# A change to a kernel

A Trainium2 kernel in raw Bass. Each change is traced through the code before it is run; then its result is given, and at the end why.

## The reference

~~~python
import numpy as np
import jax
import jax.numpy as jnp
def _softmax(x, axis=-1):
    return jax.nn.softmax(x, axis=axis)
def _gelu(x):
    return jax.nn.gelu(x, approximate=True)
def _silu(x):
    return jax.nn.silu(x)
def _sigmoid(x):
    return jax.nn.sigmoid(x)
def _layernorm(x, axis=-1, eps=1e-05):
    m = jnp.mean(x, axis=axis, keepdims=True)
    v = jnp.var(x, axis=axis, keepdims=True)
    return (x - m) / jnp.sqrt(v + eps)
def _scatter_add(tgt, idx, src, axis=0):
    return tgt.at[idx].add(src)
def _segment_sum(src, seg, n):
    return jax.ops.segment_sum(src, seg, n)
kernel_name = 'mk_cond_resid_d1_seqx_r4_9cdeb0'
def setup_inputs(seed: int=0):
    np.random.seed(seed)
    _w = jnp.asarray
    def _rec_inputs():
        import jax
        import jax.numpy as jnp
        _rk = jax.random.key(seed)
        x = -0.0003929 + 0.9999 * jax.random.normal(jax.random.fold_in(_rk, 1), (64, 64, 256), jnp.float32)
        _lenS = 64 - jax.random.randint(jax.random.fold_in(_rk, 7), (64,), 0, max(1, 64 // 4) + 1, jnp.int32)
        _lenS2 = 64 - jax.random.randint(jax.random.fold_in(_rk, 8), (64,), 0, max(1, 64 // 4) + 1, jnp.int32)
        itok_B_0_63 = jax.random.randint(jax.random.fold_in(_rk, 11), (64,), 0, 64, jnp.int32)
        return (x, itok_B_0_63)
    x, itok_B_0_63 = _rec_inputs()
    def _L0_cond_setup():
        import jax, jax.numpy as jnp
        import numpy as np
        NUM_CATEGORIES = 64
        INPUT_DIM = 256
        HIDDEN_DIM = 256
        B = 64
        S = 64
        key = jax.random.key(seed)
        kx, kc, kw = jax.random.split(key, 3)
        x = jax.random.normal(kx, (B, S, INPUT_DIM), dtype=jnp.float32)
        cat_ids = jax.random.randint(kc, (B,), 0, NUM_CATEGORIES, dtype=jnp.int32)
        W = 0.02 * jax.random.normal(kw, (NUM_CATEGORIES, INPUT_DIM, HIDDEN_DIM), dtype=jnp.float32)
        b = jnp.zeros((NUM_CATEGORIES, HIDDEN_DIM), dtype=jnp.float32)
        return {'x': x, 'cat_ids': cat_ids, 'W': W, 'b': b}
    _L0_cond_all = _L0_cond_setup()
    _L0_cond_in = {k: v for k, v in _L0_cond_all.items() if k in ('W', 'b')}
    del _L0_cond_all
    return {'x': x, 'itok_B_0_63': itok_B_0_63, 'L0_cond_W': _L0_cond_in['W'], 'L0_cond_b': _L0_cond_in['b']}
def reference(x, itok_B_0_63, L0_cond_W, L0_cond_b):
    import jax
    import jax.numpy as jnp
    def _L0_cond_ref(x, cat_ids, W, b):
        import jax, jax.numpy as jnp
        import numpy as np
        NUM_CATEGORIES = 64
        INPUT_DIM = 256
        HIDDEN_DIM = 256
        B = 64
        S = 64
        selected_W = W[cat_ids]
        selected_b = b[cat_ids]
        out = jnp.einsum('bsd,bdh->bsh', x, selected_W) + selected_b[:, None, :]
        return out
    x = x + _L0_cond_ref(x, itok_B_0_63, L0_cond_W, L0_cond_b)
    return x
_drawn_inputs = setup_inputs
def setup_inputs(seed=0):
    import zlib
    import numpy as np
    out = dict(_drawn_inputs(seed))
    spreads = {'L0_cond_b': (0.0, 0.1)}
    factors = {}
    for name, (base, spread) in spreads.items():
        noise = np.random.default_rng([zlib.crc32(name.encode()), seed]).standard_normal(out[name].shape)
        drawn = base * np.exp(spread * noise) if base else spread * noise
        out[name] = jnp.asarray(drawn.astype(out[name].dtype))
    for name, factor in factors.items():
        out[name] = (out[name] * factor).astype(out[name].dtype)
    return out
~~~

## The kernel

This version passes the check below.

~~~python
import concourse.bass as bass
from concourse import mybir
from contextlib import ExitStack
def conditional_residual(nc, x, cat_ids, w, bias, out):
    f32, bf16, i32 = mybir.dt.float32, mybir.dt.bfloat16, mybir.dt.int32
    ALU = mybir.AluOpType
    ACT = mybir.ActivationFunctionType
    P = 128
    B, S, D = x.shape
    C, _, H = w.shape
    E = D // P
    PAIR = P // S
    TILES = 2
    G = PAIR * TILES
    GROUPS = B // G
    RING = 4
    PASSES = GROUPS // RING
    SLOTS = 2
    IN_FLIGHT = 9
    OUTS = 3 * RING
    EARLY = (GROUPS - OUTS) // (PASSES - 2)
    PARTS = 3
    BAND = 32
    BANDS = B // BAND
    x_dram = x.rearrange("(g t b) s d -> g (b s) t d", t=TILES, b=PAIR)
    out_dram = out.rearrange("(n b) s d -> (b s) n d", b=PAIR)
    w_dram = w.rearrange("c (p e) h -> c p (e h)", e=E)
    with ExitStack() as ctx:
        def sb(name, shape, dt):
            return ctx.enter_context(nc.sbuf_tensor(name, shape, dt))
        def ps(name, shape, dt):
            return ctx.enter_context(nc.psum_tensor(name, shape, dt))
        def sem(name):
            return ctx.enter_context(nc.semaphore(name))
        w_sb = sb("w_sb", [P, C * E * H], f32)
        w_ring = sb("w_ring", [P, RING, G, E, H], f32)
        x_sb = sb("x_sb", [P, RING, TILES, D], f32)
        xt_sb = sb("xt_sb", [P, SLOTS, TILES, E, P], f32)
        out_sb = sb("out_sb", [P, OUTS * TILES * H], f32)
        ids_all = sb("ids_all", [C, B], i32)
        ids_col = sb("ids_col", [B, 1], i32)
        first_row = sb("first_row", [1, B], i32)
        after = sb("after", [B, B], f32)
        earlier = sb("earlier", [B, B], f32)
        repeats = sb("repeats", [B, B], bf16)
        ones_col = sb("ones_col", [B, 1], bf16)
        category = sb("category", [C, 1], f32)
        off_diagonal = sb("off_diagonal", [P, P], f32)
        ident = sb("ident", [P, P], f32)
        table = sb("table", [C, H], f32)
        has_category = sb("has_category", [C, BANDS, PARTS, BAND], f32)
        rest = out_sb[0:PARTS * BAND, -2 * BANDS * H:-BANDS * H].rearrange("p (n h) -> p n h", n=BANDS)
        low = out_sb[0:PARTS * BAND, -BANDS * H:].rearrange("p (n h) -> p n h", n=BANDS)
        mid = sb("mid", [PARTS * BAND, BANDS, H], bf16)
        bias_parts = sb("bias_parts", [PARTS * BAND, BANDS, H], bf16)
        off_band = sb("off_band", [PARTS * BAND, BAND], f32)
        own_rows = sb("own_rows", [PARTS * BAND, BAND, S], bf16)
        xt_ps = [ps(f"xt_ps{n}", [P, TILES, E, P], f32) for n in range(SLOTS)]
        out_ps = [ps(f"out_ps{n}", [P, TILES, H], f32) for n in range(RING)]
        side_ps = [ps(f"side_ps{n}", [P, 512], f32) for n in range(BANDS)]
        count_ps = side_ps[1][0:1, 0:B]
        gather_ps = [bank[0:PARTS * BAND, 0:H] for bank in side_ps]
        ids_loaded = sem("ids_loaded")
        ids_col_loaded = sem("ids_col_loaded")
        table_loaded = sem("table_loaded")
        after_made = sem("after_made")
        off_diagonal_made = sem("off_diagonal_made")
        off_band_made = sem("off_band_made")
        category_made = sem("category_made")
        earlier_made = sem("earlier_made")
        ident_made = sem("ident_made")
        own_rows_made = sem("own_rows_made")
        repeats_made = sem("repeats_made")
        counted = sem("counted")
        first_made = sem("first_made")
        has_category_made = sem("has_category_made")
        bias_gathered = sem("bias_gathered")
        split_step = sem("split_step")
        bias_split = sem("bias_split")
        x_loaded = [sem(f"x_loaded{k}") for k in range(RING)]
        w_loaded = [sem(f"w_loaded{n}") for n in range(RING * G)]
        w_copied = [sem("w_copied_by_act"), sem("w_copied_by_dve")]
        transposed = sem("transposed")
        xt_ready = sem("xt_ready")
        multiplied = sem("multiplied")
        added = sem("added")
        early_stored = sem("early_stored")
        late_stored = sem("late_stored")
        block = ctx.enter_context(nc.Block())
        def passes(eng, *stages):
            def one(i, is_first, is_last):
                for k in range(RING):
                    for ahead, do in stages:
                        over, at = divmod(k + ahead, RING)
                        if not (is_last and over):
                            do(i + over, at, is_first and not over, is_last)
            for ahead, do in stages:
                for k in range(ahead):
                    do(0, k, True, False)
            one(0, True, False)
            with eng.Fori(1, PASSES - 1) as i:
                one(i, False, False)
            one(PASSES - 1, False, True)
        def values(eng, row, start, n, top):
            return nc.values_load_multi_w_load_instructions(
                row[0:1, bass.ds(start, n)], engines=[eng.engine], min_val=0, max_val=top,
                skip_runtime_bounds_check_because="category numbers are below C by the reference's contract")[1]
        def result(i, k):
            return results(i * RING + k, TILES)
        def results(m, n):
            return out_sb[:, bass.ds((m % (OUTS * TILES // n)) * (n * H), n * H)].rearrange("p (t h) -> p t h", h=H)
        def store(eng, m, n, done):
            eng.dma_start(out_dram[:, bass.ds(m * n, n), :], results(m, n)).then_inc(done, 16)
        def last_ps(t):
            return out_ps[RING - 1][:, t, :] if t < TILES - 1 else side_ps[0][:, 0:H]
        def slot(cat):
            return w_sb[:, bass.ds(cat * (E * H), E * H)]
        def copy_weights(eng, copy, mine, i, k, first):
            if first and k == 0:
                eng.wait_ge(ids_loaded, 16)
            cats = values(eng, ids_all, (i * RING + k) * G, G, C - 1)
            if not first:
                eng.wait_ge(multiplied, (i - 1) * RING + k + 1)
            for n in range(G):
                eng.wait_ge(w_loaded[k * G + n], 16 * (i + 1))
                if n % 2 == mine:
                    copy(w_ring[:, k, n].rearrange("p e h -> p (e h)"), slot(cats[n])).then_inc(w_copied[mine], 1)
        @block.sync
        def _(sp):
            ids_dram = cat_ids.rearrange("(o b) -> o b", o=1)
            sp.dma_start(ids_all[:, :], ids_dram.to_broadcast([C, B])).then_inc(ids_loaded, 16)
            def load_weights(i, n, cat, **cond):
                over, at = divmod(n - IN_FLIGHT, RING * G)
                if over == 0:
                    sp.wait_ge(w_loaded[at], 16 * (i + 1))
                elif not isinstance(i, int):
                    sp.wait_ge(w_loaded[at], 16 * i)
                sp.dma_start(slot(cat), w_dram[bass.ds(cat, 1)].rearrange("c p f -> (c p) f"), **cond).then_inc(w_loaded[n], 16)
            cats = values(sp, ids_dram, 0, G, C - 1)
            load_weights(0, 0, cats[0])
            for n in range(1, G):
                is_new = cats[n] != cats[0]
                for m in range(1, n):
                    is_new = is_new * (cats[n] != cats[m])
                load_weights(0, n, cats[n], cond=is_new)
            sp.wait_ge(ids_loaded, 16)
            cats = values(sp, ids_all, 0, RING * G, C - 1)
            sp.wait_ge(first_made, 1)
            firsts = values(sp, first_row, 0, RING * G, 1)
            for n in range(G, RING * G):
                load_weights(0, n, cats[n], cond=firsts[n])
            with sp.Fori(1, PASSES) as i:
                cats = values(sp, ids_all, i * (RING * G), RING * G, C - 1)
                firsts = values(sp, first_row, i * (RING * G), RING * G, 1)
                for n in range(RING * G):
                    load_weights(i, n, cats[n], cond=firsts[n])
            with sp.Fori((GROUPS - OUTS) // 2, GROUPS // 2 - 1) as m:
                sp.wait_ge(added, m * 2 + 2)
                store(sp, m, 2 * TILES, late_stored)
            sp.wait_ge(added, GROUPS - 1)
            store(sp, GROUPS - 2, TILES, late_stored)
            for t in range(TILES):
                sp.wait_ge(added, GROUPS + t)
                store(sp, (GROUPS - 1) * TILES + t, 1, late_stored)
            sp.wait_ge(late_stored, 16 * (OUTS // 2 - 1 + 1 + TILES))
        @block.scalar
        def _(act):
            act.dma_start(x_sb[:, 0], x_dram[0]).then_inc(x_loaded[0], 16)
            act.dma_start(x_sb[:, 1], x_dram[1]).then_inc(x_loaded[1], 16)
            def copy(dst, src):
                return nc.scalar.activation(dst, src, ACT.Copy)
            def copy_transposes(i, k, first, last):
                act.wait_ge(transposed, i * RING + k + 1)
                if not (first and k < SLOTS):
                    act.wait_ge(multiplied, i * RING + k - SLOTS + 1)
                copy(xt_sb[:, k % SLOTS], xt_ps[k % SLOTS][:]).then_inc(xt_ready, 1)
            def copy_own(i, k, first, last):
                if first and k + 2 < RING:
                    act.dma_start(x_sb[:, k + 2], x_dram[k + 2]).then_inc(x_loaded[k + 2], 16)
                copy_weights(act, copy, 0, i, k, first)
            def transfers(i, k, first, last):
                g = i * RING + k
                if not (first and k == 0) and not (last and k > 0):
                    act.wait_ge(added, g)
                    at = (k + RING - 1) % RING
                    act.dma_start(x_sb[:, at], x_dram[bass.ds(g + RING - 1, 1)].rearrange("g p t d -> (g p) t d")).then_inc(x_loaded[at], 16)
                if not first and not last and (k + 1) % (RING // EARLY) == 0:
                    store(act, (i - 1) * EARLY + k // (RING // EARLY), TILES, early_stored)
            passes(act, (1, copy_transposes), (0, transfers), (2, copy_own))
            act.wait_ge(early_stored, 16 * (GROUPS - OUTS))
        @block.gpsimd
        def _(pool):
            def count(out, columns, step, multiplier):
                return nc.gpsimd.iota(out, pattern=[[step, columns]], base=0, channel_multiplier=multiplier,
                                      allow_small_or_imprecise_dtypes=True)
            count(off_diagonal[:], P, -1, 1).then_inc(off_diagonal_made, 1)
            count(after[:], B, 1, -1).then_inc(after_made, 1)
            pool.dma_start(ids_col[:, :], cat_ids.rearrange("(b o) -> b o", o=1)).then_inc(ids_col_loaded, 16)
            count(category[:], 1, 0, 1).then_inc(category_made, 1)
            for part in range(PARTS):
                if part == 0:
                    pool.wait_ge(category_made, 1)
                else:
                    pool.wait_ge(off_band_made, part)
                count(off_band[part * BAND:(part + 1) * BAND, :], BAND, -1, 1).then_inc(off_band_made, 1)
            pool.dma_start(table[:, :], bias).then_inc(table_loaded, 16)
        @block.vector
        def _(dve):
            nc.vector.memset(ones_col[:], 1.0)
            dve.wait_ge(off_diagonal_made, 1)
            nc.vector.tensor_scalar(ident[:], off_diagonal[:], 0.0, None, ALU.is_equal).then_inc(ident_made, 1)
            dve.wait_ge(after_made, 1)
            nc.vector.tensor_scalar(earlier[:], after[:], 0.0, None, ALU.is_gt).then_inc(earlier_made, 1)
            dve.wait_ge(off_band_made, PARTS)
            nc.vector.tensor_scalar(own_rows[:], off_band[:].unsqueeze(2).to_broadcast([PARTS * BAND, BAND, S]),
                                    0.0, None, ALU.is_equal).then_inc(own_rows_made, 1)
            dve.wait_ge(earlier_made, 1)
            dve.wait_ge(ids_loaded, 16)
            dve.wait_ge(ids_col_loaded, 16)
            nc.vector.scalar_tensor_tensor(out=repeats[:], in0=ids_all[0:B, :], scalar=ids_col[:, 0:1], in1=earlier[:],
                                           op0=ALU.is_equal, op1=ALU.mult).then_inc(repeats_made, 1)
            dve.wait_ge(category_made, 1)
            def mark_categories(n):
                ids = ids_all[:, n * BAND:(n + 1) * BAND].unsqueeze(1).to_broadcast([C, PARTS, BAND])
                nc.vector.tensor_scalar(has_category[:, n], ids, category[:, 0:1], None, ALU.is_equal).then_inc(has_category_made, 1)
            mark_categories(0)
            dve.wait_ge(counted, 1)
            nc.vector.tensor_scalar(first_row[:], count_ps, 0.0, None, ALU.is_equal).then_inc(first_made, 1)
            for n in range(1, BANDS):
                mark_categories(n)
            def split_bias(n):
                step = 4 * n
                parts = bias_parts[:, n]
                dve.wait_ge(bias_gathered, n + 1)
                nc.vector.tensor_copy(parts, gather_ps[n]).then_inc(split_step, 1)
                dve.wait_ge(split_step, step + 1)
                nc.vector.tensor_tensor(rest[:, n], gather_ps[n], parts, ALU.subtract).then_inc(split_step, 1)
                dve.wait_ge(split_step, step + 2)
                nc.vector.tensor_copy(mid[:, n], rest[:, n]).then_inc(split_step, 1)
                dve.wait_ge(split_step, step + 3)
                nc.vector.tensor_tensor(low[:, n], rest[:, n], mid[:, n], ALU.subtract).then_inc(split_step, 1)
                nc.vector.tensor_copy(parts[BAND:2 * BAND], mid[BAND:2 * BAND, n])
                dve.wait_ge(split_step, step + 4)
                nc.vector.tensor_copy(parts[2 * BAND:3 * BAND], low[2 * BAND:3 * BAND, n]).then_inc(bias_split, 1)
            def copy_own(i, k, first, last):
                copy_weights(dve, nc.vector.tensor_copy, 1, i, k, first)
                if first and k < BANDS:
                    split_bias(k)
            def add_x(i, k, first, last):
                dve.wait_ge(multiplied, i * RING + k + 1)
                if last:
                    dve.wait_ge(early_stored, 16 * (GROUPS - OUTS))
                if last and k == RING - 1:
                    for t in range(TILES):
                        dve.wait_ge(multiplied, GROUPS + t)
                        nc.vector.tensor_tensor(result(i, k)[:, t], last_ps(t), x_sb[:, k, t], ALU.add).then_inc(added, 1)
                else:
                    nc.vector.tensor_tensor(result(i, k), out_ps[k][:], x_sb[:, k], ALU.add).then_inc(added, 1)
            passes(dve, (1, copy_own), (0, add_x))
        @block.tensor
        def _(pe):
            def gather_bias():
                pe.wait_ge(table_loaded, 16)
                for n in range(BANDS):
                    pe.wait_ge(has_category_made, n + 1)
                    if n == 1:
                        pe.wait_ge(first_made, 1)
                    nc.tensor.matmul(gather_ps[n], has_category[:, n].rearrange("c p b -> c (p b)"), table[:],
                                     start=True, stop=True).then_inc(bias_gathered, 1)
            def transpose_x(i, k, first, last):
                g = i * RING + k
                pe.wait_ge(x_loaded[k], 16 * (i + 1))
                if not (first and k < SLOTS):
                    pe.wait_ge(xt_ready, g - SLOTS + 1)
                for t in range(TILES):
                    for e in range(E):
                        last = nc.tensor.transpose(xt_ps[k % SLOTS][:, t, e, :], x_sb[:, k, t, e::E], ident[:])
                last.then_inc(transposed, 1)
                if first and k == 0:
                    gather_bias()
            def products(i, k, first, last):
                g = i * RING + k
                if not first:
                    pe.wait_ge(added, (i - 1) * RING + k + 1)
                pe.wait_ge(xt_ready, g + 1)
                def matrices(t, tile_ps, new_bank):
                    for half in range(2):
                        pe.wait_ge(w_copied[half], g * TILES + t + 1)
                    for e in range(E):
                        for b in range(PAIR):
                            nc.tensor.matmul(tile_ps[b * S:(b + 1) * S], xt_sb[:, k % SLOTS, t, e, b * S:(b + 1) * S],
                                             w_ring[:, k, t * PAIR + b, e, :],
                                             start=(new_bank and e == 0), stop=False, skip_group_check=True)
                def own_bias(t, tile_ps):
                    tile = g * TILES + t
                    band, at = tile // (BAND // PAIR), tile % (BAND // PAIR)
                    return nc.tensor.matmul(tile_ps, own_rows[:, bass.ds(at * PAIR, PAIR), :], bias_parts[:, band, :],
                                            start=False, stop=True, skip_group_check=True)
                if last and k == RING - 1:
                    for t in range(TILES):
                        matrices(t, last_ps(t), True)
                        own_bias(t, last_ps(t)).then_inc(multiplied, 1)
                    return
                for t in range(TILES):
                    matrices(t, out_ps[k][:, t, :], t == 0)
                if first and k == 0:
                    pe.wait_ge(own_rows_made, 1)
                    pe.wait_ge(bias_split, 1)
                if first and k == RING - 1:
                    pe.wait_ge(bias_split, BANDS)
                for t in range(TILES):
                    done = own_bias(t, out_ps[k][:, t, :])
                done.then_inc(multiplied, 1)
            pe.wait_ge(repeats_made, 1)
            nc.tensor.matmul(count_ps, ones_col[:], repeats[:], start=True, stop=True).then_inc(counted, 1)
            pe.wait_ge(ident_made, 1)
            passes(pe, (1, transpose_x), (0, products))
_INS = ["x", "itok_B_0_63", "L0_cond_W", "L0_cond_b"]
def kernel(**inputs):
    import numpy as np
    import concourse.bacc as bacc
    from concourse import mybir as mb
    from concourse.bass_utils import run_bass_kernel_spmd
    nc = bacc.Bacc("TRN2", target_bir_lowering=False, num_devices=1)
    arrays, args = {}, []
    for name in _INS:
        a = np.ascontiguousarray(inputs[name])
        arrays[f"in_{name}"] = a
        args.append(nc.dram_tensor(f"in_{name}", a.shape, mb.dt.from_np(a.dtype), kind="ExternalInput").ap())
    shape, dtype = inputs["x"].shape, np.dtype("float32")
    out = nc.dram_tensor("out", shape, mb.dt.from_np(dtype), kind="ExternalOutput").ap()
    conditional_residual(nc, *args, out)
    return run_bass_kernel_spmd(nc, [arrays], core_ids=[0]).results[0]["out"]
~~~

## The check

Each version is built for the chip and then run in the instruction-level simulator with its race detector on. The run must end, and the outputs must be finite and agree with the reference within bounds. A version can fail by a data race, a semaphore race, a deadlock, NaN or inf, wrong values, a read of memory that it has not written, or a refusal by the build. The simulator fills memory that was never written with NaN and refuses most reads of bytes that still belong to an earlier tile.

## Change 1, to the kernel above

~~~diff
--- before.py
+++ after.py
@@ -9,22 +9,23 @@
     B, S, D = x.shape
     C, _, H = w.shape
     E = D // P
-    PAIR = P // S
-    TILES = 2
-    G = PAIR * TILES
+    J = 2
+    G = P * J // S
+    M = P // G
     GROUPS = B // G
-    RING = 4
-    PASSES = GROUPS // RING
-    SLOTS = 2
-    IN_FLIGHT = 9
-    OUTS = 3 * RING
-    EARLY = (GROUPS - OUTS) // (PASSES - 2)
+    PAIRS = GROUPS // 2
+    W_RING = 3
+    XT_RING = 3
+    OUT_BANKS = 6
+    IN_FLIGHT = 12
     PARTS = 3
     BAND = 32
     BANDS = B // BAND
-    x_dram = x.rearrange("(g t b) s d -> g (b s) t d", t=TILES, b=PAIR)
-    out_dram = out.rearrange("(n b) s d -> (b s) n d", b=PAIR)
-    w_dram = w.rearrange("c (p e) h -> c p (e h)", e=E)
+    MATRIX = E * H
+    ABSENT = C * D * H
+    TOP = 189
+    x_dram = x.rearrange("(g b) (s j) d -> (b s) g (j d)", b=G, j=J)
+    out_dram = out.rearrange("(g b) (s j) d -> (b s) g (j d)", b=G, j=J)
     with ExitStack() as ctx:
         def sb(name, shape, dt):
             return ctx.enter_context(nc.sbuf_tensor(name, shape, dt))
@@ -32,170 +33,148 @@
             return ctx.enter_context(nc.psum_tensor(name, shape, dt))
         def sem(name):
             return ctx.enter_context(nc.semaphore(name))
-        w_sb = sb("w_sb", [P, C * E * H], f32)
-        w_ring = sb("w_ring", [P, RING, G, E, H], f32)
-        x_sb = sb("x_sb", [P, RING, TILES, D], f32)
-        xt_sb = sb("xt_sb", [P, SLOTS, TILES, E, P], f32)
-        out_sb = sb("out_sb", [P, OUTS * TILES * H], f32)
+        w_sb = sb("w_sb", [P, B * MATRIX], f32)
+        w_ring = sb("w_ring", [P, W_RING, G, E, H], f32)
+        x_sb = sb("x_sb", [P, GROUPS, J, D], f32)
+        xt_sb = sb("xt_sb", [P, XT_RING, 2, J, E, P], f32)
         ids_all = sb("ids_all", [C, B], i32)
         ids_col = sb("ids_col", [B, 1], i32)
-        first_row = sb("first_row", [1, B], i32)
         after = sb("after", [B, B], f32)
-        earlier = sb("earlier", [B, B], f32)
-        repeats = sb("repeats", [B, B], bf16)
-        ones_col = sb("ones_col", [B, 1], bf16)
+        not_before = sb("not_before", [B, B], f32)
+        same = sb("same", [B, B], bf16)
+        exponent = sb("exponent", [B, 1], i32)
+        weight = sb("weight", [B, 1], i32)
+        counters = sb("counters", [B, 33], bf16)
+        base_row = sb("base_row", [1, B], f32)
+        source_row = sb("source_row", [1, B], i32)
+        first_exponent = sb("first_exponent", [33, B], i32)
+        slot_row = sb("slot_row", [33, 2, B // 2], i32)
         category = sb("category", [C, 1], f32)
         off_diagonal = sb("off_diagonal", [P, P], f32)
         ident = sb("ident", [P, P], f32)
         table = sb("table", [C, H], f32)
         has_category = sb("has_category", [C, BANDS, PARTS, BAND], f32)
-        rest = out_sb[0:PARTS * BAND, -2 * BANDS * H:-BANDS * H].rearrange("p (n h) -> p n h", n=BANDS)
-        low = out_sb[0:PARTS * BAND, -BANDS * H:].rearrange("p (n h) -> p n h", n=BANDS)
+        rest = w_ring[0:PARTS * BAND, W_RING - 1, 1]
+        low = w_ring[0:PARTS * BAND, W_RING - 1, 3]
         mid = sb("mid", [PARTS * BAND, BANDS, H], bf16)
         bias_parts = sb("bias_parts", [PARTS * BAND, BANDS, H], bf16)
         off_band = sb("off_band", [PARTS * BAND, BAND], f32)
-        own_rows = sb("own_rows", [PARTS * BAND, BAND, S], bf16)
-        xt_ps = [ps(f"xt_ps{n}", [P, TILES, E, P], f32) for n in range(SLOTS)]
-        out_ps = [ps(f"out_ps{n}", [P, TILES, H], f32) for n in range(RING)]
-        side_ps = [ps(f"side_ps{n}", [P, 512], f32) for n in range(BANDS)]
-        count_ps = side_ps[1][0:1, 0:B]
-        gather_ps = [bank[0:PARTS * BAND, 0:H] for bank in side_ps]
+        own_rows = sb("own_rows", [PARTS * BAND, BAND, M], bf16)
+        xt_ps = ps("xt_ps", [P, 2, J, E, P], f32)
+        out_ps = [ps(f"out_ps{n}", [P, J, H], f32) for n in range(OUT_BANKS)]
+        count_ps = out_ps[3]
+        gather_ps = [out_ps[4 + n][0:PARTS * BAND, 0, :] for n in range(BANDS)]
         ids_loaded = sem("ids_loaded")
         ids_col_loaded = sem("ids_col_loaded")
         table_loaded = sem("table_loaded")
         after_made = sem("after_made")
+        exponent_made = sem("exponent_made")
         off_diagonal_made = sem("off_diagonal_made")
+        category_made = sem("category_made")
         off_band_made = sem("off_band_made")
-        category_made = sem("category_made")
-        earlier_made = sem("earlier_made")
+        counters_step = sem("counters_step")
+        not_before_made = sem("not_before_made")
         ident_made = sem("ident_made")
+        base_made = sem("base_made")
+        same_made = sem("same_made")
+        counted = sem("counted")
+        source_made = sem("source_made")
+        first_read = sem("first_read")
+        slots_made = sem("slots_made")
         own_rows_made = sem("own_rows_made")
-        repeats_made = sem("repeats_made")
-        counted = sem("counted")
-        first_made = sem("first_made")
         has_category_made = sem("has_category_made")
         bias_gathered = sem("bias_gathered")
         split_step = sem("split_step")
         bias_split = sem("bias_split")
-        x_loaded = [sem(f"x_loaded{k}") for k in range(RING)]
-        w_loaded = [sem(f"w_loaded{n}") for n in range(RING * G)]
+        x_loaded = [sem(f"x_loaded{m}") for m in range(PAIRS)]
+        w_loaded = [sem(f"w_loaded{n}") for n in range(B)]
         w_copied = [sem("w_copied_by_act"), sem("w_copied_by_dve")]
         transposed = sem("transposed")
         xt_ready = sem("xt_ready")
         multiplied = sem("multiplied")
         added = sem("added")
-        early_stored = sem("early_stored")
-        late_stored = sem("late_stored")
+        stored = sem("stored")
         block = ctx.enter_context(nc.Block())
-        def passes(eng, *stages):
-            def one(i, is_first, is_last):
-                for k in range(RING):
-                    for ahead, do in stages:
-                        over, at = divmod(k + ahead, RING)
-                        if not (is_last and over):
-                            do(i + over, at, is_first and not over, is_last)
-            for ahead, do in stages:
-                for k in range(ahead):
-                    do(0, k, True, False)
-            one(0, True, False)
-            with eng.Fori(1, PASSES - 1) as i:
-                one(i, False, False)
-            one(PASSES - 1, False, True)
-        def values(eng, row, start, n, top):
+        def values(eng, row, top):
             return nc.values_load_multi_w_load_instructions(
-                row[0:1, bass.ds(start, n)], engines=[eng.engine], min_val=0, max_val=top,
-                skip_runtime_bounds_check_because="category numbers are below C by the reference's contract")[1]
-        def result(i, k):
-            return results(i * RING + k, TILES)
-        def results(m, n):
-            return out_sb[:, bass.ds((m % (OUTS * TILES // n)) * (n * H), n * H)].rearrange("p (t h) -> p t h", h=H)
-        def store(eng, m, n, done):
-            eng.dma_start(out_dram[:, bass.ds(m * n, n), :], results(m, n)).then_inc(done, 16)
-        def last_ps(t):
-            return out_ps[RING - 1][:, t, :] if t < TILES - 1 else side_ps[0][:, 0:H]
-        def slot(cat):
-            return w_sb[:, bass.ds(cat * (E * H), E * H)]
-        def copy_weights(eng, copy, mine, i, k, first):
-            if first and k == 0:
-                eng.wait_ge(ids_loaded, 16)
-            cats = values(eng, ids_all, (i * RING + k) * G, G, C - 1)
-            if not first:
-                eng.wait_ge(multiplied, (i - 1) * RING + k + 1)
-            for n in range(G):
-                eng.wait_ge(w_loaded[k * G + n], 16 * (i + 1))
-                if n % 2 == mine:
-                    copy(w_ring[:, k, n].rearrange("p e h -> p (e h)"), slot(cats[n])).then_inc(w_copied[mine], 1)
+                row, engines=[eng.engine], min_val=0, max_val=top,
+                skip_runtime_bounds_check_because="made on the chip from category numbers, which are below C")[1]
+        def slot(at):
+            return w_sb[:, bass.ds(at, MATRIX)]
+        def load_x(eng, m):
+            eng.dma_start(x_sb[:, 2 * m:2 * m + 2].rearrange("p g j d -> p g (j d)"),
+                          x_dram[:, 2 * m:2 * m + 2]).then_inc(x_loaded[m], 16)
+        def rows_ps(g, j):
+            bank = g if g < GROUPS - 1 else g + j
+            return out_ps[bank % OUT_BANKS][:, j]
+        def copy_weights(eng, copy, mine, g):
+            if g == 0:
+                eng.wait_ge(slots_made, 1)
+            slots = values(eng, slot_row[32:33, mine, 2 * g:2 * g + 2], (B - 1) * MATRIX)
+            if g >= W_RING:
+                eng.wait_ge(multiplied, g - W_RING + 1)
+            for b in range(G):
+                eng.wait_ge(w_loaded[g * G + b], 16)
+                if b % 2 == mine:
+                    copy(w_ring[:, g % W_RING, b].rearrange("p e h -> p (e h)"), slot(slots[b // 2])).then_inc(w_copied[mine], 1)
         @block.sync
         def _(sp):
-            ids_dram = cat_ids.rearrange("(o b) -> o b", o=1)
-            sp.dma_start(ids_all[:, :], ids_dram.to_broadcast([C, B])).then_inc(ids_loaded, 16)
-            def load_weights(i, n, cat, **cond):
-                over, at = divmod(n - IN_FLIGHT, RING * G)
-                if over == 0:
-                    sp.wait_ge(w_loaded[at], 16 * (i + 1))
-                elif not isinstance(i, int):
-                    sp.wait_ge(w_loaded[at], 16 * i)
-                sp.dma_start(slot(cat), w_dram[bass.ds(cat, 1)].rearrange("c p f -> (c p) f"), **cond).then_inc(w_loaded[n], 16)
-            cats = values(sp, ids_dram, 0, G, C - 1)
-            load_weights(0, 0, cats[0])
-            for n in range(1, G):
-                is_new = cats[n] != cats[0]
-                for m in range(1, n):
-                    is_new = is_new * (cats[n] != cats[m])
-                load_weights(0, n, cats[n], cond=is_new)
+            sp.dma_start(ids_all[:, :], cat_ids.rearrange("(o b) -> o b", o=1).to_broadcast([C, B])).then_inc(ids_loaded, 16)
+            def load_matrix(n, at, **how):
+                if n >= IN_FLIGHT:
+                    sp.wait_ge(w_loaded[n - IN_FLIGHT], 16)
+                sp.dma_start(w_sb[:, n * MATRIX:(n + 1) * MATRIX], bass.AP(w.tensor, at, [[MATRIX, P], [1, MATRIX]]), **how).then_inc(w_loaded[n], 16)
             sp.wait_ge(ids_loaded, 16)
-            cats = values(sp, ids_all, 0, RING * G, C - 1)
-            sp.wait_ge(first_made, 1)
-            firsts = values(sp, first_row, 0, RING * G, 1)
-            for n in range(G, RING * G):
-                load_weights(0, n, cats[n], cond=firsts[n])
-            with sp.Fori(1, PASSES) as i:
-                cats = values(sp, ids_all, i * (RING * G), RING * G, C - 1)
-                firsts = values(sp, first_row, i * (RING * G), RING * G, 1)
-                for n in range(RING * G):
-                    load_weights(i, n, cats[n], cond=firsts[n])
-            with sp.Fori((GROUPS - OUTS) // 2, GROUPS // 2 - 1) as m:
-                sp.wait_ge(added, m * 2 + 2)
-                store(sp, m, 2 * TILES, late_stored)
+            load_matrix(0, values(sp, ids_all[0:1, 0:1], C - 1)[0] * (D * H))
+            sp.wait_ge(source_made, 1)
+            for start, end in ((0, 4), (4, 16), (16, 32), (32, 48), (48, 64)):
+                sources = values(sp, source_row[0:1, start:end], C * ABSENT)
+                for n in range(max(start, 1), end):
+                    load_matrix(n, sources[n - start], bounds_check="skip_entire_dma")
+            for m in range(PAIRS - 1):
+                sp.wait_ge(added, 2 * m + 2)
+                sp.dma_start(out_dram[:, 2 * m:2 * m + 2], x_sb[:, 2 * m:2 * m + 2].rearrange("p g j d -> p g (j d)")).then_inc(stored, 16)
             sp.wait_ge(added, GROUPS - 1)
-            store(sp, GROUPS - 2, TILES, late_stored)
-            for t in range(TILES):
-                sp.wait_ge(added, GROUPS + t)
-                store(sp, (GROUPS - 1) * TILES + t, 1, late_stored)
-            sp.wait_ge(late_stored, 16 * (OUTS // 2 - 1 + 1 + TILES))
+            sp.dma_start(out_dram[:, GROUPS - 2], x_sb[:, GROUPS - 2].rearrange("p j d -> p (j d)")).then_inc(stored, 16)
+            for j in range(J):
+                sp.wait_ge(added, GROUPS + j)
+                sp.dma_start(out_dram[:, GROUPS - 1, j * D:(j + 1) * D], x_sb[:, GROUPS - 1, j]).then_inc(stored, 16)
+            sp.wait_ge(stored, 16 * (PAIRS - 1 + 1 + J))
         @block.scalar
         def _(act):
-            act.dma_start(x_sb[:, 0], x_dram[0]).then_inc(x_loaded[0], 16)
-            act.dma_start(x_sb[:, 1], x_dram[1]).then_inc(x_loaded[1], 16)
+            act.dma_start(ids_col[:, :], cat_ids.rearrange("(b o) -> b o", o=1)).then_inc(ids_col_loaded, 16)
+            load_x(act, 0)
+            act.dma_start(table[:, :], bias).then_inc(table_loaded, 16)
+            load_x(act, 1)
+            load_x(act, 2)
             def copy(dst, src):
                 return nc.scalar.activation(dst, src, ACT.Copy)
-            def copy_transposes(i, k, first, last):
-                act.wait_ge(transposed, i * RING + k + 1)
-                if not (first and k < SLOTS):
-                    act.wait_ge(multiplied, i * RING + k - SLOTS + 1)
-                copy(xt_sb[:, k % SLOTS], xt_ps[k % SLOTS][:]).then_inc(xt_ready, 1)
-            def copy_own(i, k, first, last):
-                if first and k + 2 < RING:
-                    act.dma_start(x_sb[:, k + 2], x_dram[k + 2]).then_inc(x_loaded[k + 2], 16)
-                copy_weights(act, copy, 0, i, k, first)
-            def transfers(i, k, first, last):
-                g = i * RING + k
-                if not (first and k == 0) and not (last and k > 0):
-                    act.wait_ge(added, g)
-                    at = (k + RING - 1) % RING
-                    act.dma_start(x_sb[:, at], x_dram[bass.ds(g + RING - 1, 1)].rearrange("g p t d -> (g p) t d")).then_inc(x_loaded[at], 16)
-                if not first and not last and (k + 1) % (RING // EARLY) == 0:
-                    store(act, (i - 1) * EARLY + k // (RING // EARLY), TILES, early_stored)
-            passes(act, (1, copy_transposes), (0, transfers), (2, copy_own))
-            act.wait_ge(early_stored, 16 * (GROUPS - OUTS))
+            def copy_transposes(m):
+                act.wait_ge(transposed, 2 * m + 2)
+                if m >= XT_RING:
+                    act.wait_ge(multiplied, 2 * (m - XT_RING) + 2)
+                copy(xt_sb[:, m % XT_RING].rearrange("p g j e s -> p (g j e s)"), xt_ps[:].rearrange("p g j e s -> p (g j e s)")).then_inc(xt_ready, 1)
+            copy_transposes(0)
+            copy_transposes(1)
+            copy_weights(act, copy, 0, 0)
+            load_x(act, 3)
+            copy_weights(act, copy, 0, 1)
+            for m in range(PAIRS):
+                if m + 4 < PAIRS:
+                    load_x(act, m + 4)
+                for g in (2 * m + 2, 2 * m + 3):
+                    if g < GROUPS:
+                        copy_weights(act, copy, 0, g)
+                if m + 2 < PAIRS:
+                    copy_transposes(m + 2)
         @block.gpsimd
         def _(pool):
-            def count(out, columns, step, multiplier):
-                return nc.gpsimd.iota(out, pattern=[[step, columns]], base=0, channel_multiplier=multiplier,
+            def count(out, columns, step, multiplier, base=0):
+                return nc.gpsimd.iota(out, pattern=[[step, columns]], base=base, channel_multiplier=multiplier,
                                       allow_small_or_imprecise_dtypes=True)
+            count(after[:], B, 1, -1).then_inc(after_made, 1)
+            count(exponent[:], 1, 0, -2, TOP).then_inc(exponent_made, 1)
             count(off_diagonal[:], P, -1, 1).then_inc(off_diagonal_made, 1)
-            count(after[:], B, 1, -1).then_inc(after_made, 1)
-            pool.dma_start(ids_col[:, :], cat_ids.rearrange("(b o) -> b o", o=1)).then_inc(ids_col_loaded, 16)
             count(category[:], 1, 0, 1).then_inc(category_made, 1)
             for part in range(PARTS):
                 if part == 0:
@@ -203,31 +182,40 @@
                 else:
                     pool.wait_ge(off_band_made, part)
                 count(off_band[part * BAND:(part + 1) * BAND, :], BAND, -1, 1).then_inc(off_band_made, 1)
-            pool.dma_start(table[:, :], bias).then_inc(table_loaded, 16)
         @block.vector
         def _(dve):
-            nc.vector.memset(ones_col[:], 1.0)
+            nc.vector.memset(counters[:], 0.0).then_inc(counters_step, 1)
+            dve.wait_ge(after_made, 1)
+            nc.vector.tensor_scalar(not_before[:], after[:], 0.0, None, ALU.is_ge).then_inc(not_before_made, 1)
+            dve.wait_ge(exponent_made, 1)
+            nc.vector.tensor_scalar(weight[:], exponent[:], 23, None, ALU.logical_shift_left).then_inc(counters_step, 1)
+            dve.wait_ge(counters_step, 2)
+            nc.vector.memset(counters[:, 0:1], 1.0).then_inc(counters_step, 1)
+            nc.vector.tensor_copy(counters[:, 32:33], weight[:].bitcast(f32)).then_inc(counters_step, 1)
             dve.wait_ge(off_diagonal_made, 1)
             nc.vector.tensor_scalar(ident[:], off_diagonal[:], 0.0, None, ALU.is_equal).then_inc(ident_made, 1)
-            dve.wait_ge(after_made, 1)
-            nc.vector.tensor_scalar(earlier[:], after[:], 0.0, None, ALU.is_gt).then_inc(earlier_made, 1)
             dve.wait_ge(off_band_made, PARTS)
-            nc.vector.tensor_scalar(own_rows[:], off_band[:].unsqueeze(2).to_broadcast([PARTS * BAND, BAND, S]),
+            nc.vector.tensor_scalar(own_rows[:], off_band[:].unsqueeze(2).to_broadcast([PARTS * BAND, BAND, M]),
                                     0.0, None, ALU.is_equal).then_inc(own_rows_made, 1)
-            dve.wait_ge(earlier_made, 1)
+            dve.wait_ge(not_before_made, 1)
             dve.wait_ge(ids_loaded, 16)
             dve.wait_ge(ids_col_loaded, 16)
-            nc.vector.scalar_tensor_tensor(out=repeats[:], in0=ids_all[0:B, :], scalar=ids_col[:, 0:1], in1=earlier[:],
-                                           op0=ALU.is_equal, op1=ALU.mult).then_inc(repeats_made, 1)
+            nc.vector.scalar_tensor_tensor(out=same[:], in0=ids_all[0:B, :], scalar=ids_col[:, 0:1], in1=not_before[:],
+                                           op0=ALU.is_equal, op1=ALU.mult).then_inc(same_made, 1)
+            nc.vector.tensor_scalar(base_row[:], ids_all[0:1, :], float(D * H), -float(ABSENT), ALU.mult, ALU.add).then_inc(base_made, 1)
+            dve.wait_ge(base_made, 1)
+            dve.wait_ge(counted, 1)
+            nc.vector.scalar_tensor_tensor(out=source_row[:], in0=count_ps[0:1, 0, 0:B], scalar=float(ABSENT), in1=base_row[:],
+                                           op0=ALU.mult, op1=ALU.add).then_inc(source_made, 1)
+            nc.vector.tensor_scalar(first_exponent[32:33, :], count_ps[32:33, 0, 0:B].bitcast(i32), 23, None,
+                                    ALU.logical_shift_right).then_inc(first_read, 1)
             dve.wait_ge(category_made, 1)
-            def mark_categories(n):
+            for n in range(BANDS):
                 ids = ids_all[:, n * BAND:(n + 1) * BAND].unsqueeze(1).to_broadcast([C, PARTS, BAND])
                 nc.vector.tensor_scalar(has_category[:, n], ids, category[:, 0:1], None, ALU.is_equal).then_inc(has_category_made, 1)
-            mark_categories(0)
-            dve.wait_ge(counted, 1)
-            nc.vector.tensor_scalar(first_row[:], count_ps, 0.0, None, ALU.is_equal).then_inc(first_made, 1)
-            for n in range(1, BANDS):
-                mark_categories(n)
+            dve.wait_ge(first_read, 1)
+            nc.vector.tensor_scalar(slot_row[32:33], first_exponent[32:33, :].rearrange("o (i half) -> o half i", half=2),
+                                    -float(MATRIX // 2), float(TOP * MATRIX // 2), ALU.mult, ALU.add).then_inc(slots_made, 1)
             def split_bias(n):
                 step = 4 * n
                 parts = bias_parts[:, n]
@@ -242,79 +230,86 @@
                 nc.vector.tensor_copy(parts[BAND:2 * BAND], mid[BAND:2 * BAND, n])
                 dve.wait_ge(split_step, step + 4)
                 nc.vector.tensor_copy(parts[2 * BAND:3 * BAND], low[2 * BAND:3 * BAND, n]).then_inc(bias_split, 1)
-            def copy_own(i, k, first, last):
-                copy_weights(dve, nc.vector.tensor_copy, 1, i, k, first)
-                if first and k < BANDS:
-                    split_bias(k)
-            def add_x(i, k, first, last):
-                dve.wait_ge(multiplied, i * RING + k + 1)
-                if last:
-                    dve.wait_ge(early_stored, 16 * (GROUPS - OUTS))
-                if last and k == RING - 1:
-                    for t in range(TILES):
-                        dve.wait_ge(multiplied, GROUPS + t)
-                        nc.vector.tensor_tensor(result(i, k)[:, t], last_ps(t), x_sb[:, k, t], ALU.add).then_inc(added, 1)
+            def add_x(g):
+                if g < GROUPS - 1:
+                    dve.wait_ge(multiplied, g + 1)
+                    nc.vector.tensor_tensor(x_sb[:, g], out_ps[g % OUT_BANKS][:], x_sb[:, g], ALU.add).then_inc(added, 1)
                 else:
-                    nc.vector.tensor_tensor(result(i, k), out_ps[k][:], x_sb[:, k], ALU.add).then_inc(added, 1)
-            passes(dve, (1, copy_own), (0, add_x))
+                    for j in range(J):
+                        dve.wait_ge(multiplied, GROUPS + j)
+                        nc.vector.tensor_tensor(x_sb[:, g, j], rows_ps(g, j), x_sb[:, g, j], ALU.add).then_inc(added, 1)
+            split_bias(0)
+            copy_weights(dve, nc.vector.tensor_copy, 1, 0)
+            split_bias(1)
+            copy_weights(dve, nc.vector.tensor_copy, 1, 1)
+            for g in range(GROUPS):
+                add_x(g)
+                if g + 2 < GROUPS:
+                    copy_weights(dve, nc.vector.tensor_copy, 1, g + 2)
         @block.tensor
         def _(pe):
-            def gather_bias():
-                pe.wait_ge(table_loaded, 16)
-                for n in range(BANDS):
-                    pe.wait_ge(has_category_made, n + 1)
-                    if n == 1:
-                        pe.wait_ge(first_made, 1)
-                    nc.tensor.matmul(gather_ps[n], has_category[:, n].rearrange("c p b -> c (p b)"), table[:],
-                                     start=True, stop=True).then_inc(bias_gathered, 1)
-            def transpose_x(i, k, first, last):
-                g = i * RING + k
-                pe.wait_ge(x_loaded[k], 16 * (i + 1))
-                if not (first and k < SLOTS):
-                    pe.wait_ge(xt_ready, g - SLOTS + 1)
-                for t in range(TILES):
+            def transpose_pair(m):
+                pe.wait_ge(x_loaded[m], 16)
+                if m > 0:
+                    pe.wait_ge(xt_ready, m)
+                for half in range(2):
+                    for j in range(J):
+                        for e in range(E):
+                            made = nc.tensor.transpose(xt_ps[:, half, j, e, :], x_sb[:, 2 * m + half, j, e::E], ident[:])
+                    made.then_inc(transposed, 1)
+            def own_bias(g, first):
+                band, at = g * G // BAND, g * G % BAND
+                if g >= OUT_BANKS:
+                    pe.wait_ge(added, min(g, GROUPS - 2) - OUT_BANKS + 2)
+                rows = own_rows[:, at:at + G, :]
+                if g == GROUPS - 1:
+                    for j in range(J):
+                        nc.tensor.matmul(rows_ps(g, j), rows, bias_parts[:, band, :], start=True, stop=False, skip_group_check=True)
+                    return None
+                return nc.tensor.matmul(out_ps[g % OUT_BANKS][:], rows,
+                                        bias_parts[:, band, :].unsqueeze(1).to_broadcast([PARTS * BAND, J, H]),
+                                        start=first, stop=not first, skip_group_check=True)
+            def products(g, bias_first):
+                pe.wait_ge(xt_ready, g // 2 + 1)
+                for half in range(2):
+                    pe.wait_ge(w_copied[half], 2 * g + 2)
+                for j in range(J):
                     for e in range(E):
-                        last = nc.tensor.transpose(xt_ps[k % SLOTS][:, t, e, :], x_sb[:, k, t, e::E], ident[:])
-                last.then_inc(transposed, 1)
-                if first and k == 0:
-                    gather_bias()
-            def products(i, k, first, last):
-                g = i * RING + k
-                if not first:
-                    pe.wait_ge(added, (i - 1) * RING + k + 1)
-                pe.wait_ge(xt_ready, g + 1)
-                def matrices(t, tile_ps, new_bank):
-                    for half in range(2):
-                        pe.wait_ge(w_copied[half], g * TILES + t + 1)
-                    for e in range(E):
-                        for b in range(PAIR):
-                            nc.tensor.matmul(tile_ps[b * S:(b + 1) * S], xt_sb[:, k % SLOTS, t, e, b * S:(b + 1) * S],
-                                             w_ring[:, k, t * PAIR + b, e, :],
-                                             start=(new_bank and e == 0), stop=False, skip_group_check=True)
-                def own_bias(t, tile_ps):
-                    tile = g * TILES + t
-                    band, at = tile // (BAND // PAIR), tile % (BAND // PAIR)
-                    return nc.tensor.matmul(tile_ps, own_rows[:, bass.ds(at * PAIR, PAIR), :], bias_parts[:, band, :],
-                                            start=False, stop=True, skip_group_check=True)
-                if last and k == RING - 1:
-                    for t in range(TILES):
-                        matrices(t, last_ps(t), True)
-                        own_bias(t, last_ps(t)).then_inc(multiplied, 1)
-                    return
-                for t in range(TILES):
-                    matrices(t, out_ps[k][:, t, :], t == 0)
-                if first and k == 0:
-                    pe.wait_ge(own_rows_made, 1)
-                    pe.wait_ge(bias_split, 1)
-                if first and k == RING - 1:
-                    pe.wait_ge(bias_split, BANDS)
-                for t in range(TILES):
-                    done = own_bias(t, out_ps[k][:, t, :])
-                done.then_inc(multiplied, 1)
-            pe.wait_ge(repeats_made, 1)
-            nc.tensor.matmul(count_ps, ones_col[:], repeats[:], start=True, stop=True).then_inc(counted, 1)
+                        for b in range(G):
+                            made = nc.tensor.matmul(rows_ps(g, j)[b * M:(b + 1) * M],
+                                                    xt_sb[:, g // 2 % XT_RING, g % 2, j, e, b * M:(b + 1) * M],
+                                                    w_ring[:, g % W_RING, b, e, :],
+                                                    start=not bias_first and j == 0 and e == 0,
+                                                    stop=bias_first and e == E - 1, skip_group_check=True)
+                    if g == GROUPS - 1 or (bias_first and j == J - 1):
+                        made.then_inc(multiplied, 1)
+            pe.wait_ge(counters_step, 4)
+            pe.wait_ge(same_made, 1)
+            nc.tensor.matmul(count_ps[0:33, 0, 0:B], counters[:], same[:], start=True, stop=True).then_inc(counted, 1)
             pe.wait_ge(ident_made, 1)
-            passes(pe, (1, transpose_x), (0, products))
+            transpose_pair(0)
+            pe.wait_ge(table_loaded, 16)
+            for n in range(BANDS):
+                pe.wait_ge(has_category_made, n + 1)
+                nc.tensor.matmul(gather_ps[n], has_category[:, n].rearrange("c p b -> c (p b)"), table[:],
+                                 start=True, stop=True).then_inc(bias_gathered, 1)
+            transpose_pair(1)
+            for g in range(2):
+                products(g, False)
+            pe.wait_ge(own_rows_made, 1)
+            pe.wait_ge(bias_split, 1)
+            for g in range(2):
+                own_bias(g, False).then_inc(multiplied, 1)
+            transpose_pair(2)
+            pe.wait_ge(slots_made, 1)
+            pe.wait_ge(bias_split, BANDS)
+            for m in range(1, PAIRS):
+                for g in (2 * m, 2 * m + 1):
+                    own_bias(g, True)
+                for g in (2 * m, 2 * m + 1):
+                    products(g, True)
+                if m + 2 < PAIRS:
+                    transpose_pair(m + 2)
 _INS = ["x", "itok_B_0_63", "L0_cond_W", "L0_cond_b"]
 def kernel(**inputs):
     import numpy as np
~~~

### Trace

1. The diff, in order.
   - Constants: J=2, G=128·2/64=4, M=32, GROUPS=16, PAIRS=8, rings of 3, six output banks, and new DRAM views.
   - Buffers: `w_sb` is indexed by position, `x_sb` holds all of x, and `counters`, `base_row`, `source_row`, `first_exponent` and `slot_row` are new. `rest` and `low` move into `w_ring` slot 2.
   - PSUM: `xt_ps` is one tensor, and the count and gather results live in `out_ps[3..5]`.
   - Semaphores: 64 `w_loaded`, 8 `x_loaded`, one `stored`, and several small ones.
   - SP uses a hand-built AP with `bounds_check`, and stores from `x_sb`. ACT, Pool, DVE and PE are reordered and unrolled.

2. Space. `w_sb` 131072, `w_ring` 24576, `x_sb` 32768 and `xt_sb` 12288 give 200704 B. The small tensors are: 256·7 for `ids_all`, `after`, `not_before`, `base_row`, `source_row`, `first_exponent` and `slot_row`; 128 `same`; 66 `counters`; 16 for four columns; 512+512 `off_diagonal` and `ident`; 1024 `table`; 768 `has_category`; 1024+1024+128+2048 for the bias parts. They add 9042, total 209746 of about 208 KiB. The old large buffers also sum to 200704 and its small ones to over 10000, so the new total is smaller. PSUM: `xt_ps` is 4096 B = 2 banks, plus 6, which is 8.

3. Layout. In `x_dram`, b steps 64·256=16384 elements and s steps 512 for 32, so (b s) merges to 128 partitions with step 512. Row b·32+s holds sequence rows 2s and 2s+1. The weight AP gives partition p elements 512p..512p+511, that is rows 2p and 2p+1, matching `e::E` in the transposes. The output view is the same.

4. Are duplicates detected exactly? `after[k,b]`=b−k and `not_before` keeps k≤b, so column 0 of `counters` gives a count ≥1. `source_row` = count·4194304 + cat·65536 − 4194304. Count 1 gives cat·65536, whose last element is at most C·D·H−1. Count 2 gives at least ABSENT. All values are multiples of 65536 up to 2^28, exact in fp32.

5. Does the exponent trick hold? `exponent`=189−2k, shifted by 23 it is 2^(62−2k), from 2^62 to 2^−64, exact in bf16. A sum starting at first k lies below 4/3 of the leading term, so its exponent field is 189−2k. `slot_row` = −256·(189−2k)+256·189 = 512k, a slot start. The Trainium skill (VectorE scalar operands) says logical shifts are exact on raw 32-bit lanes and the immediate is raw, which the integer 23 suits. The halves layout puts position 4g+b at [b%2, 2g+b//2], and the reader takes `slots[b // 2]`.

6. DVE setup. `counters_step` runs memset 1, weight 2, then a wait for 2 before column 0 and column 32 are written; PE waits for 4. `base_made`, `first_read` and `slots_made` each separate a writer from its dependent read. The count matmul writes partitions 0..32; the reads start at 0 and 32. Only one operand of `source_row`'s instruction is in PSUM. ACT, DVE and SP register loads wait on `slots_made` or `source_made`.

7. Loads. SP load n waits on `w_loaded[n-12]`, each semaphore rising once to 16. ACT and DVE wait for every position in order, even those not their own, so the first occurrence k≤n has landed before `slot(...)` is read. A skipped transfer must still raise its semaphore; the handling of `bounds_check="skip_entire_dma"` is not printed. The conditional form before it had the same demand, but that does not prove this one.

8. Temporary aliases. `rest` and `low` are `w_ring[:,2,1]` and `[:,2,3]`, each [96,2,256]. ACT writes only b=0 and 2. DVE writes b=1 and 3 of group 2 after add_x(0), whose wait for `multiplied` follows PE's wait for group 1's DVE copies, made after both splits.

9. Early banks. Count in bank 3: PE reaches `own_bias(3, True)` after `slots_made`, which follows both count reads. Gathers in banks 4 and 5: `own_bias(4, True)` follows `bias_split` 2. Products 0 and 1 use banks 0 and 1.

10. Accumulation. For g<2, start is set at j=0, e=0 for each b; every b owns one 32-partition quadrant, so only its own bits clear. At j=1, e=0 clear bits cause overwrite, e=1 adds, and the bias adds last. For g≥2 the bias matmul starts the whole 512-column bank over 128 partitions and all products add. The PSUM page of the Trainium skill describes exactly this bank × quadrant region. Output starts 0, 32, 64 and 96 are legal column tiles for M=32.

11. Bank reuse, the suspicious constant. For g=6 the wait is added≥2, needed 1. For g=14 it is 10, needed 9. For g=15 it is min(15,14)−6+2=10; `rows_ps(15,0)` is bank 3, last read by add 9, needing 10. `rows_ps(15,1)` is 16%6=4, last read by add 10, needing 11. Does anything else order add 10? Before `own_bias(15)` PE ran `products(13)`, which waited `w_copied[1]`≥28. DVE makes the 28th copy in `copy_weights(13)`, after `add_x(11)` in its FIFO. So add 10 is complete; the bank is free.

12. Rings. Weight slot g%3 is rewritten after multiplied≥g−2, when product g−3 is done. xt slot m%3 waits 2(m−3)+2. `transpose_pair(m)` waits `xt_ready`≥m, so the single `xt_ps` has been read; each half is one bank. In-place `x_sb` adds follow `multiplied`, which follows the transposes on PE.

13. Deadlock by hand. ACT does transposes 0, 1, copies 0, 1, then 2, 3, then transpose 2; copy 3 needs multiplied 1, raised by `own_bias(0)` before `transpose_pair(2)`. Middle, m=4: ACT copy 11 needs multiplied 9, product 8, whose xt copy 4 was issued earlier. DVE copy(g) follows add(g−2), whose product precedes product g on PE; own_bias(9) needs added 5. Last: products(15) raises 16 then 17, adds raise 16 then 17, and SP's 7+1+2 stores give 160, its final wait.

14. Weighing. No unordered access or cycle appears. The riskiest access is `own_bias(15)` on bank 4, closed by `pe.wait_ge(w_copied[half], 2 * g + 2)` at g=13. The remaining uncertainty is builder behaviour around the skipped DMA and the hand-built AP. The forecast is a pass.

Verdict before the run: it passes the check (chance of passing: 83 in 100).

### Result

The version passed the check.

## Why change 1 passed

A near version failed with a data race:

~~~text
PsumBankConflict: PSUM bank conflict (core 0): DVE READ(out_ps3) and the earlier PE WRITE(out_ps3) both use PSUM bank 5, partitions 0-31, and nothing orders them: the earlier instruction is PE instruction #336 and engine DVE is only synchronized with PE instructions through #331.
Prior Instruction I-1643 :  PE Matmult out=[dt.float32@out_ps3_set+256:[[512, 32], [1, 256]]] in=[dt.float32@w_ring_set+256:[[6144, 128], [1, 256]], dt.float32@xt_sb_set+1920:[[3072, 128], [1, 32]]] start_tensor_calc=False stop_tensor_calc=True tile_size=(128, 32) tile_position=(0, 0) 
[cut]
~~~

From that version to this one:

~~~diff
--- before.py
+++ after.py
@@ -105,4 +105,7 @@
             eng.dma_start(x_sb[:, 2 * m:2 * m + 2].rearrange("p g j d -> p g (j d)"),
                           x_dram[:, 2 * m:2 * m + 2]).then_inc(x_loaded[m], 16)
+        def rows_ps(g, j):
+            bank = g if g < GROUPS - 1 else g + j
+            return out_ps[bank % OUT_BANKS][:, j]
         def copy_weights(eng, copy, mine, g):
             if g == 0:
@@ -229,12 +232,11 @@
                 nc.vector.tensor_copy(parts[2 * BAND:3 * BAND], low[2 * BAND:3 * BAND, n]).then_inc(bias_split, 1)
             def add_x(g):
-                done = out_ps[g % OUT_BANKS]
                 if g < GROUPS - 1:
                     dve.wait_ge(multiplied, g + 1)
-                    nc.vector.tensor_tensor(x_sb[:, g], done[:], x_sb[:, g], ALU.add).then_inc(added, 1)
+                    nc.vector.tensor_tensor(x_sb[:, g], out_ps[g % OUT_BANKS][:], x_sb[:, g], ALU.add).then_inc(added, 1)
                 else:
                     for j in range(J):
                         dve.wait_ge(multiplied, GROUPS + j)
-                        nc.vector.tensor_tensor(x_sb[:, g, j], done[:, j], x_sb[:, g, j], ALU.add).then_inc(added, 1)
+                        nc.vector.tensor_tensor(x_sb[:, g, j], rows_ps(g, j), x_sb[:, g, j], ALU.add).then_inc(added, 1)
             split_bias(0)
             copy_weights(dve, nc.vector.tensor_copy, 1, 0)
@@ -259,6 +261,11 @@
                 band, at = g * G // BAND, g * G % BAND
                 if g >= OUT_BANKS:
-                    pe.wait_ge(added, g - OUT_BANKS + 1)
-                return nc.tensor.matmul(out_ps[g % OUT_BANKS][:], own_rows[:, at:at + G, :],
+                    pe.wait_ge(added, min(g, GROUPS - 2) - OUT_BANKS + 2)
+                rows = own_rows[:, at:at + G, :]
+                if g == GROUPS - 1:
+                    for j in range(J):
+                        nc.tensor.matmul(rows_ps(g, j), rows, bias_parts[:, band, :], start=True, stop=False, skip_group_check=True)
+                    return None
+                return nc.tensor.matmul(out_ps[g % OUT_BANKS][:], rows,
                                         bias_parts[:, band, :].unsqueeze(1).to_broadcast([PARTS * BAND, J, H]),
                                         start=first, stop=not first, skip_group_check=True)
@@ -270,5 +277,5 @@
                     for e in range(E):
                         for b in range(G):
-                            made = nc.tensor.matmul(out_ps[g % OUT_BANKS][b * M:(b + 1) * M, j, :],
+                            made = nc.tensor.matmul(rows_ps(g, j)[b * M:(b + 1) * M],
                                                     xt_sb[:, g // 2 % XT_RING, g % 2, j, e, b * M:(b + 1) * M],
                                                     w_ring[:, g % W_RING, b, e, :],
~~~

The tightest spot is group 15. PE raises `multiplied` after j=0 and goes on to j=1, while DVE already reads j=0. `bank = g if g < GROUPS - 1 else g + j` puts the halves in `out_ps[3]` and `out_ps[4]`.

The near version kept both in `out_ps[g % OUT_BANKS]`. Its message shows the PE write `out_ps3_set+256`, which is j=1. `xt_sb_set+1920` is 1024+512+256+128: slot 1, second group of the pair, j=1, e=1. `w_ring_set+256` is slot 0, b=0, e=1. Those offsets fit groups 3, 9 and 15 alike; the instruction numbers pick group 15. PE issues 339 matmuls and transposes in the near version, and counted from 1 group 15's products are the last 16, #324 to #339: #331 is the last j=0 product, which raises `multiplied` to 16, and #336 is the j=1, e=1, b=0 product. The DVE read is the j=0 add, `done[:, j]`, since DVE is synchronized only through PE #331 and the j=1 add waits for #339. Disjoint columns do not help. The message, and the Trainium skill's PSUM page, decide by bank and 32-partition quadrant.

Borrowing bank 4 needs group 10's add, the 11th, while `min(g, GROUPS - 2) - OUT_BANKS + 2` gives only 10. `pe.wait_ge(w_copied[half], 2 * g + 2)` in `products(13)` closes that: its 28th DVE copy follows `add_x(11)`.

The trace in hindsight. The forecast was right, but the central risk went unargued: no step asks whether DVE's read of group 15's j=0 meets PE's writes for j=1. Step 11 decided it as far as it went; it names banks 3 and 4 and correctly closes bank 4's reuse.

Step 6 is false: "ACT, DVE and SP register loads wait on slots_made or source_made". SP's first load, from `ids_all[0:1, 0:1]`, waits on `ids_loaded`.

Step 10 is false: "For g≥2 the bias matmul starts the whole 512-column bank". Group 15 issues two 256-column matmuls, one in each of two banks.

Step 7 left open whether a skipped transfer raises its semaphore; the pass settles that for the simulator only, chip not run.

To carry over. When a last group is split so that one engine reads the first half while PE still writes the second, check that the halves sit in different PSUM banks, then check separately that the borrowed bank's previous reader has finished.
